# A change to a kernel

A Trainium2 kernel in raw Bass. Each change is traced through the code before it is run; then its result is given, and at the end why.

## The inputs

From the reference program:

~~~python
kernel_name = 'mk_seq_postln_d1_jaxref_r4_1d5d1b'
~~~

The reference program's inputs, by name, type and shape:

~~~text
L0_attn_hidden_states: float32 [4, 512, 512]
L0_attn_Wq: float32 [512, 1024]
L0_attn_Wk: float32 [512, 1024]
L0_attn_Wv: float32 [512, 2048]
L0_attn_Wg: float32 [512, 2048]
L0_attn_Ws: float32 [512, 1024]
L0_attn_Wo: float32 [2048, 512]
L0_attn_g_norm_weight: float32 [128]
L0_ffn_U: float32 [8, 512, 64]
L0_ffn_V: float32 [8, 64, 512]
L0_ffn_W1: float32 [512, 512]
L0_ffn_b1: float32 [512]
L0_ffn_W2: float32 [512, 8]
L0_ffn_b2: float32 [8]
~~~

## The kernel

This version passes the check below. Parts that the changes do not touch are left out, as marked.

~~~python
from contextlib import ExitStack
import concourse.bass as bass
from concourse import mybir
from concourse.alu_op_type import AluOpType as ALU
ACT = mybir.ActivationFunctionType
F32 = mybir.dt.float32
F32R = mybir.dt.float32r
AX_X = mybir.AxisListType.X
P = 128
BANK = 512
B, T, D = 4, 512, 512
H, DK, DV, M = 16, 64, 128, 64
# ... lines 13 to 17 left out
CH = T // P
CELLS = PAIRS * B
VW = 2 * DV
NT = B * CH
KR = K_EXP * R_EXP
class Cell:
    def __init__(self, j, b):
        self.j, self.b = j, b
    def shifted(self, by):
        return Cell(self.j, self.b + by)
# ... lines 28 to 30 left out
    def count(self, per_cell, k=0):
        fixed = per_cell * self.b + k
        return fixed if self.j is None else self.j * (per_cell * B) + fixed
P_USES = ["vg0", "vg1", "wo0", "wo1", "vg2", "vg3", "s", "q", "k", "a0", "a1"]
AHEAD = ("s", "q", "k", "a0", "a1")
def p_turn(cell, use):
# ... lines 37 to 47 left out
    n, before = line[at - 2] if at >= 2 else (None, None)
    return at % 2, None if n is None else (cell.shifted(n - cell.b), before)
class Carried:
    def __init__(self, nc, ctx):
        self.nc = nc
        def sb(name, shape, dt=F32):
            return ctx.enter_context(nc.sbuf_tensor(name, shape, dt))
        def sem(name):
            return ctx.enter_context(nc.semaphore(name))
# ... lines 57 to 73 left out
        with ExitStack() as early:
            def later(name, shape, dt=F32):
                return early.enter_context(nc.sbuf_tensor(name, shape, dt))
            with ExitStack() as turned:
                self.v_raw = turned.enter_context(nc.sbuf_tensor("v_raw", [P, KT, KR], F32))
# ... lines 79 to 87 left out
            self.x1t = later("x1t_hi", [P, KT, T], F32R), later("x1t_lo", [P, KT, T], F32R)
# ... lines 89 to 96 left out
    def prep_high(self, act, n):
        if n % KT == 0:
            act.wait_ge((self.v_in, self.u_in)[n // KT], 16)
        self.nc.scalar.activation(self.prep_part(n, 0), self.prep_raw(n), ACT.Copy).then_inc(self.prep_hi, 1)
# ... lines 101 to 106 left out
    def w1_high(self, act, kt):
        if kt == 0:
            act.wait_ge(self.w1_in, 16)
        self.nc.scalar.activation(self.w1[0][:, kt, :], self.w1_raw[:, kt, :], ACT.Copy).then_inc(self.w1_hi_done, 1)
# ... lines 111 to 114 left out
    def w2_high(self, act):
        act.wait_ge(self.w2_in, 16)
        act.wait_ge(self.w2_zeroed, 1)
        self.nc.scalar.activation(self.w2_pad[:, :, 0:K_EXP], self.w2_raw[:], ACT.Copy).then_inc(self.w2_hi_done, 1)
# ... lines 119 to 137 left out
    def norm1_apply(self, dve, g):
        dve.wait_ge(self.rstd1, g + 1)
        for t in range(CH):
            self.nc.vector.tensor_scalar(self.tile(g, t), self.tile(g, t), self.mv1[:, t, 0:1], self.rs1[:, t:t + 1],
                                         ALU.subtract, ALU.mult).then_inc(self.x1_done, 1)
# ... lines 143 to 148 left out
    def x_high(self, act, g, kt, bank_):
        act.wait_ge(self.x_turned, g * KT + kt + 1)
        self.nc.scalar.activation(self.x1t[0][:, kt, :], bank_[:], ACT.Copy).then_inc(self.x_hi, 1)
# ... lines 152 to 173 left out
        @block.vector
        def _(dve):
            att.vector(dve)
            ffn.vector(dve)
        @block.tensor
        def _(pe):
            att.tensor(pe)
            ffn.tensor(pe)
class Stage:
    pass
def attention(nc, whole, car, x, XT, Wq, Wk, Wv, Wg, Ws, Wo, g_norm, UT, VT, W1, b1, W2, b2):
    acc, ident, minus_half = car.acc, car.ident, car.minus_half
    ctx = ExitStack()
    with ctx:
        def sb(name, shape, dt=F32):
            return ctx.enter_context(nc.sbuf_tensor(name, shape, dt))
        def bank(name):
            return whole.enter_context(nc.psum_tensor(name, [P, BANK], F32))
        def sem(name):
            return whole.enter_context(nc.semaphore(name))
        HALF = D // 2
        B11, B21, B22, T1, T2, T3, T4 = range(7)
        A11, A12, A22, A21 = range(4)
        S1, S2, S3, S4 = range(4)
        xt_hi, xt_lo = [], []
        for b in range(B):
            xt_hi.append(sb(f"xt_hi{b}", [P, KT, T], F32R))
            xt_lo.append(sb(f"xt_lo{b}", [P, KT, T], F32R))
        wsqk_hi = sb("wsqk_hi", [P, 3, KT, P], F32R)
        wsqk_lo = sb("wsqk_lo", [P, 3, KT, P], F32R)
        wvg_hi = sb("wvg_hi", [P, KT, 2 * VW], F32R)
        wvg_lo = sb("wvg_lo", [P, KT, 2 * VW], F32R)
        wo_hi = sb("wo_hi", [P, 7, HALF], F32R)
        wo_lo = sb("wo_lo", [P, 7, HALF], F32R)
        sums = sb("sums", [P, 2, CH, P])
        a21 = sb("a21", [P, 2, P])
        raw = sb("raw", [P, 3, BANK])
# ... lines 211 to 220 stand in the diff
        hv = sb("hv", [P, CH - 1, VW])
        y = sb("y", [P, CH, 2, DV])
        k_t = sb("k_t", [P, T])
        q_t = sb("q_t", [P, T])
        with ExitStack() as product:
            yt_hi = product.enter_context(nc.sbuf_tensor("yt_hi", [P, 2, 3, P], F32R))
            yt_lo = product.enter_context(nc.sbuf_tensor("yt_lo", [P, 2, 3, P], F32R))
            s_hi, s_lo = [None, None], [None, None]
            for half in range(2):
                s_hi[half] = product.enter_context(nc.sbuf_tensor(f"s_hi{half}", [P, CH, P], F32R))
                s_lo[half] = product.enter_context(nc.sbuf_tensor(f"s_lo{half}", [P, CH, P], F32R))
        ww_t = sb("ww_t", [P, CH, 2, P])
        pz_t = sb("pz_t", [P, T])
        rz_t = sb("rz_t", [P, T])
        sb("rest", [P, CH * DV])
        ws_t = sb("ws_t", [P, CH, 2, P])
        causal = sb("causal", [P, P])
        own = sb("own", [P, 2, M])
        gn = sb("gn", [P, 2])
        top = sb("top", [P, 2 * CH])
        esum = sb("esum", [P, 2 * CH])
        esq = sb("esq", [P, 2 * CH])
        osq = sb("osq", [P, 2 * CH])
        ovar = sb("ovar", [P, 2 * CH])
        orstd = sb("orstd", [P, 2 * CH])
        PB = [bank("p0"), bank("p1")]
        TB = [bank("t0"), bank("t1")]
# ... lines 248 to 254 stand in the diff
            return OB if cell.b == CELLS else SB[0]
        x_in = [None] + [sem(f"x_in{b}") for b in range(1, B)]
        x0_in = [sem(f"x0_in{kt}") for kt in range(KT)]
        acc_in = [sem(f"acc_in{b}") for b in range(B)]
        raw_in = [sem(f"raw_in{i}") for i in range(3)]
        gn_in = sem("gn_in")
        w_hi_done = sem("w_hi_done")
        w_lo_done = sem("w_lo_done")
        wo_scaled, wo_summed, wo_hi_done = sem("wo_scaled"), sem("wo_summed"), sem("wo_hi_done")
        a21_done, s_summed, s_hi_done, s_lo_done = sem("a21_done"), sem("s_summed"), sem("s_hi_done"), sem("s_lo_done")
        m1_done, m24_done, m5_done, u2_done, c_done, a_done = (
            sem("m1_done"), sem("m24_done"), sem("m5_done"), sem("u2_done"), sem("c_done"), sem("a_done"))
        m1_read, m24_read, m5_read, u2_read, c_read = (
            sem("m1_read"), sem("m24_read"), sem("m5_read"), sem("u2_read"), sem("c_read"))
        wo_lo_done = sem("wo_lo_done")
        const_done = sem("const_done")
        own_done = sem("own_done")
        xb_zeroed = sem("xb_zeroed")
        gn_half = sem("gn_half")
# ... lines 274 to 280 stand in the diff
        weights, values = sem("weights"), sem("values")
# ... lines 282 to 293 stand in the diff
        added = sem("added")
        def tokens(c):
            return slice(c * P, (c + 1) * P)
        def load_piece(sp, J, name, i):
            slot = raw[:, i % 3, :]
            if name == "sqk":
                w = (Ws, Wq, Wk)[i]
                src = w.rearrange("(k p) n -> p k n", p=P)[:, :, bass.ds(J * P, P)]
                sp.dma_start(slot.rearrange("p (k n) -> p k n", k=KT), src).then_inc(raw_in[i % 3], 16)
            elif name == "vg":
                kt = i - 3
                for half, w in ((0, Wv), (1, Wg)):
                    src = w[kt * P:(kt + 1) * P, bass.ds(J * VW, VW)]
                    sp.dma_start(slot[:, half * VW:(half + 1) * VW], src).then_inc(raw_in[i % 3], 16)
            else:
                h = i - 7
                src = Wo[bass.ds(J * VW + h * DV, DV), :]
                sp.dma_start(slot, src).then_inc(raw_in[i % 3], 16)
        LANDED = {0: (0, 1), 3: (0, 3), 6: (0, 5), 1: (1, 1), 4: (1, 3), 7: (1, 4), 2: (2, 1), 5: (2, 3), 8: (2, 4)}
        PER_PAIR = (5, 4, 4)
        def wait_landed(eng, J, i):
            slot, k = LANDED[i]
            eng.wait_ge(raw_in[slot], J * (16 * PER_PAIR[slot]) + 16 * k)
        def name_of(i):
            return "sqk" if i < 3 else "vg" if i < 7 else "wo"
        def part(i, which):
            if i < 3:
                return (wsqk_hi, wsqk_lo)[which][:, i, :, :].rearrange("p k n -> p (k n)")
            return (wvg_hi, wvg_lo)[which][:, i - 3, :]
        bank_v0, bank_v1 = [PB[p_turn(Cell(None, CELLS - 1), use)[0]] for use in ("vg2", "vg3")]
        X1 = [bank_v0, bank_v1, TB[0], XB]
        def first(cell):
            return cell.j is None and cell.b == 0
        def sync_part(sp):
            xv = x.rearrange("b (n p) d -> b p n d", p=P)
            xtv = XT.rearrange("b (k p) t -> b p k t", p=P)
            load_piece(sp, 0, name_of(0), 0)
# ... lines 331 to 394 left out
        def cell_gpsimd(pool, cell, J=None, wo_J=None, last=False):
# ... lines 396 to 400 left out
            if not first(cell):
                sums_low(pool, cell.shifted(-1), 0)
                sums_low(pool, cell.shifted(-1), 1)
# ... lines 404 to 434 left out
        def split_high(act, J, i, release):
# ... lines 436 to 438 left out
            nc.scalar.activation(part(i, 0), raw[:, i % 3, :], ACT.Copy).then_inc(w_hi_done, 1)
        def rows_scaled(act, J):
            for i in (7, 8):
                wait_landed(act, J, i)
            for piece in row_pieces:
                nc.scalar.activation(piece, piece, ACT.Copy, scale=gn[:, 1:2]).then_inc(wo_scaled, 1)
        def rows_high(act, J, parts=range(4)):
# ... lines 446 to 449 left out
            for k in parts:
# ... lines 451 to 453 left out
                nc.scalar.activation(wo_hi[:, where, :].rearrange("p k n -> p (k n)"), src,
                                     ACT.Copy).then_inc(wo_hi_done, 1)
# ... lines 456 to 459 left out
        def queries_scalar(act, m):
            bk, _ = p_turn(m.shifted(-1), "q")
# ... lines 462 to 464 left out
            nc.scalar.activation(q_t[:], ps[:], ACT.Copy, scale=scale).then_inc(q_done, 1)
        def keys_scalar(act, m):
            bk, _ = p_turn(m.shifted(-1), "k")
            act.wait_ge(k_proj, m.count(1, 1))
            nc.scalar.activation(k_t[:], PB[bk][:], ACT.Copy).then_inc(k_done, 1)
        def values_scalar(act, cell, c):
            bk, _ = p_turn(cell, f"vg{c}")
            act.wait_ge(vg_proj, cell.count(CH, c + 1))
            nc.scalar.activation(v_tok[:, c, :], PB[bk][:, 0:VW], ACT.Copy).then_inc(v_done, 1)
            if c >= 2 or not first(cell):
                act.wait_ge(gate_done, cell.count(CH, c - 1))
            nc.scalar.activation(th[:, c % 2, :], PB[bk][:, VW:2 * VW], ACT.Tanh,
                                 scale=0.5).then_inc(th_done, 1)
        def keep_values(act, cell, c):
            act.wait_ge(hv_summed, cell.count(CH - 1, c + 1))
            nc.scalar.activation(hv[:, c, :], XB[:, P:P + VW], ACT.Copy).then_inc(hv_kept, 1)
        def y_high(act, cell, half):
            prev = cell.shifted(-1)
            act.wait_ge(y_turned, prev.count(2, half + 1))
            nc.scalar.activation(a21[:, half, :], Y_BANK[half][:, 3 * P:], ACT.Copy).then_inc(a21_done, 1)
            nc.scalar.activation(yt_hi[:, half, :, :].rearrange("p a t -> p (a t)"), Y_BANK[half][:, 0:3 * P],
                                 ACT.Copy).then_inc(yt_hi_done, 1)
        def sums_high(act, cell, half):
            act.wait_ge(s_summed, cell.shifted(-1).count(8, 4 * half + 4))
            nc.scalar.activation(s_hi[half][:], sums[:, half, :, :], ACT.Copy).then_inc(s_hi_done, 1)
        def x_high(act, b):
            for kt in range(KT):
                act.wait_ge(*((x0_in[kt], 16) if b == 0 else (x_in[b], 16)))
                nc.scalar.activation(xt_hi[b][:, kt, :], acc[:, b * CH + kt, :], ACT.Copy).then_inc(xt_hi_done, 1)
        def cell_scalar(act, cell, J=None, wo_J=None, last=False):
            nxt = cell.shifted(1)
            act.wait_ge(e_turned, cell.count(1, 1))
            nc.scalar.activation(e_tok[:, :, 1:3, :], E_BANK[:].rearrange("p (c h m) -> p c h m", c=CH, h=2),
                                 ACT.Copy).then_inc(e_tok_done, 1)
            act.wait_ge(k_turned, cell.count(1, 1))
            nc.scalar.activation(k_tok[:].rearrange("p c n -> p (c n)"), K_BANK[:, 0:(CH - 1) * P],
                                 ACT.Copy).then_inc(k_tok_done, 1)
            if J is not None:
                for i, used in ((0, s_proj), (1, q_proj), (2, k_proj)):
                    split_high(act, J, i, (used, J * B))
            if wo_J is not None and wo_J > 0:
                rows_scaled(act, wo_J)
            if last:
                for n in (0, 1):
                    car.prep_high(act, n)
            values_scalar(act, cell, 0)
            if last:
# ... lines 512 to 519 stand in the diff
            if not first(cell):
                y_high(act, cell, 1)
                sums_high(act, cell, 0)
            keep_values(act, cell, 1)
            if not first(cell):
                sums_high(act, cell, 1)
            if first(cell):
                x_high(act, 1)
            act.wait_ge(ok_less_top, cell.count(1, 1))
            flat = ok[:].rearrange("p c h m -> p (c h m)")
            nc.scalar.activation(flat, flat, ACT.Exp).then_inc(exp_done, 1)
            if cell.b == 1:
                x_high(act, 3)
            if last:
                for n in range(KT, 2 * KT):
                    car.prep_high(act, n)
            if cell.b == CELLS - 2:
                for kt in range(KT):
                    car.w1_high(act, kt)
# ... lines 539 to 546 stand in the diff
            if wo_J == 0:
                rows_high(act, 0, (0, 1))
            elif wo_J is not None:
                rows_high(act, wo_J)
            if J is not None:
                for i in range(3, 6):
                    split_high(act, J, i, (vg_proj, J * (B * CH)))
            if not last:
                slots_scalar(act, nxt)
                queries_scalar(act, nxt)
            if J is not None:
                split_high(act, J, 6, (vg_proj, J * (B * CH)))
            if not last:
                keys_scalar(act, nxt)
            if first(cell):
                rows_high(act, 0, (2, 3))
                x_high(act, 2)
            if last:
                for kt in range(KT):
                    car.x_high(act, 0, kt, X1[kt])
            for h in range(2):
                act.wait_ge(values, cell.count(2, h + 1))
                for c in range(CH):
                    g = c * 2 + h
                    nc.scalar.activation(y[:, c, h, :], O_BANK[h][:, c * DV:(c + 1) * DV],
                                         ACT.Square, accum_out=osq[:, g:g + 1]).then_inc(osq_done, 1)
        def scalar_part(act):
            split_high(act, 0, 0, None)
            x_high(act, 0)
            split_high(act, 0, 1, None)
            split_high(act, 0, 2, None)
            split_high(act, 0, 3, None)
            slots_scalar(act, Cell(None, 0))
            queries_scalar(act, Cell(None, 0))
            split_high(act, 0, 4, None)
            split_high(act, 0, 5, None)
            keys_scalar(act, Cell(None, 0))
            split_high(act, 0, 6, None)
            act.wait_ge(gn_in, 16)
            nc.scalar.activation(gn[:, 1:2], gn[:, 0:1], ACT.Copy, scale=0.5).then_inc(gn_half, 1)
# ... lines 587 to 592 left out
        def slots_vector(dve, m):
            bk, _ = p_turn(m.shifted(-1), "s")
# ... lines 595 to 597 left out
        def sums_vector(dve, m):
            dve.wait_ge(e_done, m.count(1, 1))
            e = e_t[:, m.b % 2, :]
            nc.vector.tensor_tensor_scan(rz_t[:], e, e, 0.0, ALU.add, ALU.bypass).then_inc(z_done, 1)
        def inverse_vector(dve, m):
            dve.wait_ge(z_done, m.count(1, 1))
            nc.vector.reciprocal(rz_t[:], rz_t[:]).then_inc(rz_done, 1)
        def scores_kept(dve, m, h):
            bk, _ = p_turn(m.shifted(-1), f"a{h}")
            dve.wait_ge(scores, m.count(2, h + 1))
            nc.vector.tensor_tensor(
                ws_t[:, :, h, :], PB[bk][:].rearrange("p (c t) -> p c t", c=CH),
                causal[:].rearrange("p (a t) -> p a t", a=1).broadcast_to([P, CH, P]),
                ALU.mult).then_inc(scores_masked, 1)
        def weights_kept(dve, cell, h):
            dve.wait_ge(weights, cell.count(2, h + 1))
            nc.vector.tensor_tensor(
                ww_t[:, :, h, :], SB[h][:].rearrange("p (c t) -> p c t", c=CH),
                causal[:].rearrange("p (a t) -> p a t", a=1).broadcast_to([P, CH, P]),
                ALU.mult).then_inc(weights_masked, 1)
        def gate_vector(dve, cell, c):
            bk, _ = p_turn(cell, f"vg{c}")
            dve.wait_ge(th_done, cell.count(CH, c + 1))
            if c == 0 and not first(cell):
                dve.wait_ge(y_done, cell.count(2 * CH, 0))
            nc.vector.scalar_tensor_tensor(out=gate[:, c, :], in0=th[:, c % 2, :], scalar=1.0,
                                           in1=PB[bk][:, VW:2 * VW], op0=ALU.add,
                                           op1=ALU.mult).then_inc(gate_done, 1)
        def y_vector(dve, prev):
            dve.wait_ge(orstd_done, prev.count(1, 1))
            dve.wait_ge(gate_done, prev.count(CH, CH))
            for c in range(CH):
                for h in range(2):
                    g = c * 2 + h
                    nc.vector.scalar_tensor_tensor(
                        out=y[:, c, h, :], in0=O_BANK[h][:, c * DV:(c + 1) * DV],
                        scalar=orstd[:, g:g + 1], in1=gate[:, c, h * DV:(h + 1) * DV],
                        op0=ALU.mult, op1=ALU.mult).then_inc(y_done, 1)
        def y_low(dve, cell, half):
            prev = cell.shifted(-1)
            dve.wait_ge(yt_hi_done, prev.count(2, half + 1))
            nc.vector.tensor_tensor(yt_lo[:, half, :, :].rearrange("p a t -> p (a t)"), Y_BANK[half][:, 0:3 * P],
                                    yt_hi[:, half, :, :].rearrange("p a t -> p (a t)").bitcast(F32),
                                    ALU.subtract).then_inc(yt_lo_done, 1)
        def y_sums(dve, cell, half, meanwhile=None):
            prev = cell.shifted(-1)
            blk = Y_BANK[half][:].rearrange("p (a t) -> p a t", a=CH)
            out_ = sums[:, half, :, :]
            dve.wait_ge(yt_hi_done, prev.count(2, half + 1))
            nc.vector.tensor_tensor(out_[:, S1, :], a21[:, half, :], blk[:, A22, :], ALU.add).then_inc(s_summed, 1)
            nc.vector.tensor_tensor(out_[:, S3, :], blk[:, A11, :], a21[:, half, :], ALU.subtract).then_inc(s_summed, 1)
            dve.wait_ge(s_summed, prev.count(8, 4 * half + 1))
            nc.vector.tensor_tensor(out_[:, S2, :], out_[:, S1, :], blk[:, A11, :], ALU.subtract).then_inc(s_summed, 1)
            if meanwhile is not None:
                meanwhile()
            dve.wait_ge(s_summed, prev.count(8, 4 * half + 3))
            nc.vector.tensor_tensor(out_[:, S4, :], blk[:, A12, :], out_[:, S2, :], ALU.subtract).then_inc(s_summed, 1)
        def kept(dve, cell, c, summed, done, dst, src, rows_own):
            dve.wait_ge(summed, cell.count(CH - 1, c + 1))
            nc.vector.tensor_tensor(dst, src, rows_own, ALU.mult).then_inc(done, 1)
# ... lines 658 to 660 left out
        def add_m24(dve, cell, i):
            prev = cell.shifted(-1)
            bk, _ = p_turn(cell, f"wo{i}")
            left = row_tiles(prev)[:, i, :, 0:HALF]
            if prev.b < B and i == 0:
                dve.wait_ge(acc_in[prev.b], 16)
            dve.wait_ge(m24_done, prev.count(2, i + 1))
            nc.vector.tensor_tensor(left, PB[bk][:].rearrange("p (c n) -> p c n", c=2), left, ALU.add).then_inc(m24_read, 1)
        def add_m1(dve, cell):
            prev = cell.shifted(-1)
# ... lines 671 to 674 left out
        def add_m5(dve, cell):
            prev = cell.shifted(-1)
            lower = row_tiles(prev)[:, :, 1, HALF:D]
            dve.wait_ge(m5_done, prev.count(1, 1))
            nc.vector.tensor_tensor(lower, C_BANK[:].rearrange("p (i n) -> p i n", i=2), lower, ALU.add).then_inc(m5_read, 1)
        def add_u2(dve, cell):
            prev = cell.shifted(-1)
            upper = row_tiles(prev)[:, :, 0, HALF:D]
            dve.wait_ge(u2_done, prev.count(1, 1))
            nc.vector.tensor_tensor(upper, u_bank(cell)[:].rearrange("p (i n) -> p i n", i=2), upper, ALU.add).then_inc(u2_read, 1)
        def add_c(dve, cell):
            prev = cell.shifted(-1)
            upper = row_tiles(prev)[:, :, 0, HALF:D]
            dve.wait_ge(c_done, prev.count(1, 1))
            dve.wait_ge(u2_read, prev.count(1, 1))
            nc.vector.tensor_tensor(upper, C_BANK[:].rearrange("p (i n) -> p i n", i=2), upper, ALU.add).then_inc(c_read, 1)
        def add_u3(dve, cell):
            prev = cell.shifted(-1)
            lower = row_tiles(prev)[:, :, 1, :].rearrange("p i (h n) -> p i h n", h=2)
            dve.wait_ge(a_done, prev.count(1, 1))
            dve.wait_ge(m1_read, prev.count(1, 1))
            dve.wait_ge(m5_read, prev.count(1, 1))
            nc.vector.tensor_tensor(lower, u_bank(cell)[:].rearrange("p (i a n) -> p i a n", i=2, a=1).broadcast_to([P, 2, 2, HALF]),
                                    lower, ALU.add).then_inc(added, 1)
        def x_low(dve, b, parts=range(KT)):
            for kt in parts:
                dve.wait_ge(xt_hi_done, b * KT + kt + 1)
                nc.vector.tensor_tensor(xt_lo[b][:, kt, :], acc[:, b * CH + kt, :],
                                        xt_hi[b][:, kt, :].bitcast(F32), ALU.subtract).then_inc(xt_lo_done, 1)
        def cell_vector(dve, cell, last=False):
            nxt = cell.shifted(1)
            if not first(cell):
                y_vector(dve, cell.shifted(-1))
            def keep_keys(c):
                kept(dve, cell, c, hk_summed, hk_kept, hk[:, c, :], XB[:, 0:P], own[:])
            gate_vector(dve, cell, 0)
            keep_keys(0)
            gate_vector(dve, cell, 1)
            keep_keys(1)
            if not first(cell):
                y_low(dve, cell, 0)
                y_sums(dve, cell, 0, meanwhile=lambda: keep_keys(2))
# ... lines 717 to 738 stand in the diff
                x_low(dve, 1, (2, 3))
            else:
# ... lines 741 to 748 stand in the diff
                                           op1=ALU.mult).then_inc(esq_done, 1)
            if not last:
                gate_vector(dve, cell, 2)
            if 0 < cell.b < B - 1:
                x_low(dve, cell.b + 1, (2, 3))
            if not first(cell):
                add_m5(dve, cell)
                add_u2(dve, cell)
            if last:
                car.norm1_apply(dve, 0)
                gate_vector(dve, cell, 2)
            gate_vector(dve, cell, 3)
# ... lines 761 to 766 stand in the diff
                dve.wait_ge(added, CELLS - B + 1)
                car.norm1_tile(dve, 0, 0)
                car.norm1_tile(dve, 0, 1)
            if last:
                car.x_low(dve, 0, 0, X1[0])
            else:
                slots_vector(dve, nxt)
                sums_vector(dve, nxt)
                inverse_vector(dve, nxt)
            weights_kept(dve, cell, 0)
            weights_kept(dve, cell, 1)
            if last:
                for kt in range(1, KT):
                    car.x_low(dve, 0, kt, X1[kt])
                car.w2_low(dve)
            if not last:
                scores_kept(dve, nxt, 0)
                scores_kept(dve, nxt, 1)
            if first(cell):
                x_low(dve, 2, (0, 1))
            if cell.b == CELLS - 2:
                car.norm1_tile(dve, 0, 2)
                car.norm1_tile(dve, 0, 3)
            dve.wait_ge(osq_done, cell.count(2 * CH, 2 * CH))
            dve.wait_ge(esq_done, cell.count(1, 1))
            nc.vector.scalar_tensor_tensor(out=ovar[:], in0=osq[:], scalar=1.0 / DV, in1=esq[:], op0=ALU.mult,
                                           op1=ALU.add).then_inc(ovar_done, 1)
            if cell.b == CELLS - 2:
                car.norm1_var(dve, 0)
        def vector_part(dve):
            nc.vector.memset(ident[:], 0.0).then_inc(own_done, 1)
            nc.vector.memset(causal[:], 1.0).then_inc(own_done, 1)
            nc.vector.memset(own[:], 0.0).then_inc(own_done, 1)
            nc.vector.memset(XB[:], 0.0).then_inc(xb_zeroed, 1)
            nc.vector.memset(e_tok[:], 0.0).then_inc(own_done, 1)
            nc.vector.memset(car.w2_pad[:].bitcast(F32), 0.0).then_inc(car.w2_zeroed, 1)
            dve.wait_ge(own_done, 4)
            nc.vector.memset(own[0:M, 0, :], 1.0).then_inc(own_done, 1)
            nc.vector.memset(own[M:P, 1, :], 1.0).then_inc(own_done, 1)
# ... lines 806 to 835 left out
        def feature_proj(pe, m, i, done, between=None):
            bk, before = p_turn(m.shifted(-1), "sqk"[i])
            wait_read(pe, p_read, before)
            b = m.batch
            if first(m):
# ... lines 841 to 850 left out
                for kt in range(KT):
                    if i == 0:
                        pe.wait_ge(xt_lo_done, kt + 1)
                    mm = nc.tensor.matmul(PB[bk][:], wsqk_hi[:, i, kt, :], xt_lo[b][:, kt, :], start=False,
                                          stop=(kt == KT - 1))
                mm.then_inc(done, 1)
# ... lines 857 to 863 left out
        def token_proj(pe, cell, c):
            bk, before = p_turn(cell, f"vg{c}")
            wait_read(pe, p_read, before)
            if c == 0 and first(cell):
                for kt in range(KT):
# ... lines 869 to 872 left out
                    mm = nc.tensor.matmul(PB[bk][:], xt_lo[0][:, kt, 0:P], wvg_hi[:, kt, :], start=False, stop=last_pass)
                mm.then_inc(vg_proj, 1)
                return
            if c == 0 and cell.batch == 0 and not first(cell):
                pe.wait_ge(w_lo_done, (cell.b // B) * 7 + 7)
            t = tokens(c)
# ... lines 879 to 881 left out
        def turned(bank_, blocks, done):
            for i, blk in enumerate(blocks):
                last = nc.tensor.transpose(bank_[:, i * P:(i + 1) * P], blk, ident[:])
            last.then_inc(done, 1)
        def turned_y(pe, cell, half):
            pe.wait_ge(y_done, cell.count(2 * CH, 0))
            a, b = 2 * half, 2 * half + 1
            turned(Y_BANK[half], [y[:, a, 0, :], y[:, a, 1, :], y[:, b, 1, :], y[:, b, 0, :]], y_turned)
        def row_product(out_, left, which, right, begin, done):
            hi, lo = left
            nc.tensor.matmul(out_, hi[:, which, :], wo_hi[:, right, :], start=begin, stop=True, skip_group_check=True)
            nc.tensor.matmul(out_, hi[:, which, :], wo_lo[:, right, :], start=False, stop=True, skip_group_check=True)
            mm = nc.tensor.matmul(out_, lo[:, which, :], wo_hi[:, right, :], start=False, stop=True, skip_group_check=True)
            if done is not None:
                mm.then_inc(done, 1)
        def rows_first(pe, cell):
            prev = cell.shifted(-1)
# ... lines 899 to 921 left out
        def rows_second(pe, cell):
            prev = cell.shifted(-1)
# ... lines 924 to 929 left out
        def rows_third(pe, cell):
            prev = cell.shifted(-1)
# ... lines 932 to 937 left out
        def head_blocks(banks, keys, queries, done):
            for c in range(CH):
                t = tokens(c)
                for h, own_rows in enumerate((slice(0, DK), slice(DK, P))):
                    mm = nc.tensor.matmul(banks[h][:, t], keys[own_rows, t], queries[own_rows, t],
                                          start=(c == 0), stop=True, skip_group_check=True)
                    if c == CH - 1:
                        mm.then_inc(done, 1)
        def scores_ahead(pe, m):
            pe.wait_ge(q_done, m.count(1, 1))
            pe.wait_ge(k_done, m.count(1, 1))
            head_blocks([PB[p_turn(m.shifted(-1), use)[0]] for use in ("a0", "a1")], k_t, q_t, scores)
        def slots_turned(pe, cell):
            pe.wait_ge(e_done, cell.count(1, 1))
            turned(E_BANK, [e_t[:, cell.b % 2, tokens(c)] for c in range(CH)], e_turned)
        def cell_tensor(pe, cell, last=False):
            nxt = cell.shifted(1)
            e = e_t[:, cell.b % 2, :]
            if not first(cell):
                slots_turned(pe, cell)
            turned(K_BANK, [k_t[:, tokens(c)] for c in range(CH - 1)], k_turned)
            def running_keys(c):
                if c > 0:
                    pe.wait_ge(hk_kept, cell.count(CH - 1, c))
                elif first(cell):
                    pe.wait_ge(xb_zeroed, 1)
                for h in range(2):
                    mm = nc.tensor.matmul(XB[h * DK:(h + 1) * DK, h * M:(h + 1) * M], k_tok[:, c, h * DK:(h + 1) * DK],
                                          e_tok[:, c, 1 + h, :], start=(c == 0), stop=True, skip_group_check=True)
                mm.then_inc(hk_summed, 1)
            def running_values(c):
                pe.wait_ge(v_done, cell.count(CH, c + 1))
                pe.wait_ge(hk_kept, cell.count(CH - 1, min(c + 2, CH - 1)))
                if c > 0:
                    pe.wait_ge(hv_kept, cell.count(CH - 1, c))
                for h in range(2):
                    mm = nc.tensor.matmul(XB[h * M:(h + 1) * M, P + h * DV:P + (h + 1) * DV], e_tok[:, c, 1 + h, :],
                                          v_tok[:, c, h * DV:(h + 1) * DV], start=False, stop=True, skip_group_check=True)
                mm.then_inc(hv_summed, 1)
            token_proj(pe, cell, 0)
            token_proj(pe, cell, 1)
# ... lines 979 to 1019 stand in the diff
                feature_proj(pe, nxt, 1, q_proj)
                feature_proj(pe, nxt, 2, k_proj)
            else:
                pe.wait_ge(gate_done, cell.count(CH, CH - 1))
                car.x_turn(pe, 0, 0, X1[0])
                pe.wait_ge(gate_done, cell.count(CH, CH))
                car.x_turn(pe, 0, 1, X1[1])
                pe.wait_ge(c_read, cell.count(1, 0))
                car.x_turn(pe, 0, 2, X1[2])
            pe.wait_ge(pz_t_done, cell.count(1, 1))
            pe.wait_ge(k_tok_done, cell.count(1, 1))
            pe.wait_ge(added, cell.count(1, 0))
            head_blocks(SB, e, pz_t, weights)
            pe.wait_ge(hv_kept, cell.count(CH - 1, CH - 1))
            if last:
                car.x_turn(pe, 0, 3, X1[3])
            for c in range(1, CH):
                for h in range(2):
                    rows_own = slice(h * M, (h + 1) * M)
                    nc.tensor.matmul(O_BANK[h][:, c * DV:(c + 1) * DV], pz_t[rows_own, tokens(c)],
                                     hv[rows_own, c - 1, h * DV:(h + 1) * DV], start=(c == 1), stop=True, skip_group_check=True)
            if not last:
                scores_ahead(pe, nxt)
            pe.wait_ge(v_done, cell.count(CH, CH))
            pe.wait_ge(weights_masked, cell.count(2, 2))
            for h in range(2):
                for c in range(CH):
                    mm = nc.tensor.matmul(O_BANK[h][:, c * DV:(c + 1) * DV], ww_t[:, c, h, :],
                                          v_tok[:, c, h * DV:(h + 1) * DV],
                                          start=False, stop=True, skip_group_check=True)
                mm.then_inc(values, 1)
        def tensor_part(pe):
            pe.wait_ge(const_done, 1)
            def keep_warm(n):
                for _ in range(n):
                    nc.tensor.transpose(TB[1][:, 0:P], ident[:], ident[:])
            m = Cell(None, 0)
# ... lines 1057 to 1065 left out
        def tail_turns(pe):
            turned_y(pe, Cell(None, CELLS), 0)
            turned_y(pe, Cell(None, CELLS), 1)
# ... lines 1069 to 1092 left out
        def tail_sums_first(dve):
            add_m24(dve, Cell(None, CELLS), 0)
            add_m24(dve, Cell(None, CELLS), 1)
# ... lines 1096 to 1114 left out
        stage.hidden_banks, stage.turn_banks = [SB[0], SB[1], XB, OB], [bank_v0, bank_v1]
        stage.weight_banks = [TB[1], TB[0]]
        return stage
def experts(nc, whole, car, att, out):
# ... lines 1119 to 1122 left out
    with ctx:
        def sb(name, shape, dt=F32):
            return ctx.enter_context(nc.sbuf_tensor(name, shape, dt))
        def sem(name):
            return whole.enter_context(nc.semaphore(name))
        sb("carried", [P, car.later_tiles, KT * D])
        ht, ht_hi = sb("ht", [P, KT, T]), sb("ht_hi", [P, KT, T], F32R)
# ... lines 1130 to 1133 left out
        lt = sb("lt", [P, T])
# ... lines 1135 to 1137 left out
        ht_lo, wt_lo = sb("ht_lo", [P, KT, T], F32R), sb("wt_lo", [P, CH, KT, P], F32R)
# ... lines 1139 to 1178 left out
        def scalar_part(act):
            act.wait_ge(car.small_in, 16 * (KT + 1))
            def hidden(g, n):
# ... lines 1182 to 1184 left out
                nc.scalar.activation(ht_hi[:, n, :], ht[:, n, :], ACT.Copy).then_inc(h_hi_done, 1)
            def group(g, last):
# ... lines 1187 to 1197 left out
                nc.scalar.activation(lt[:], logit_banks(g)[0][:], ACT.Copy).then_inc(lt_done, 1)
                act.wait_ge(a_less_top, g + 1)
                nc.scalar.activation(alpha[:], alpha[:], ACT.Exp).then_inc(a_exp, 1)
                for kind, k in PE_TURNS:
                    if kind == "w":
                        act.wait_ge(w_turned, g * CH + k + 1)
                        nc.scalar.activation(wt_hi[:, k, :, :].rearrange("p a t -> p (a t)"),
                                             WT[k % 2][:], ACT.Copy).then_inc(w_hi, 1)
# ... lines 1206 to 1209 left out
        def vector_part(dve):
# ... lines 1211 to 1227 left out
            def norm2(g, i, tiles):
                dve.wait_ge(rstd2, g + i + 1)
                for t in range(tiles.start, tiles.stop):
                    nc.vector.tensor_scalar(tile(g, t), tile(g, t), mv2[:, t, 0:1], rs2[:, t:t + 1],
                                            ALU.subtract, ALU.mult).then_inc(x2_done, 1)
            def group(g, last):
# ... lines 1234 to 1239 left out
                by_token = logit_banks(g)[1][:].rearrange("p (t n) -> p t n", t=CH)
                nc.vector.tensor_tensor(alpha[:], by_token[:, :, 0:K_EXP],
# ... lines 1242 to 1244 left out
                nc.vector.tensor_tensor(alpha[:], by_token[:, :, K_EXP:2 * K_EXP], alpha[:],
                                        ALU.add).then_inc(a_biased, 1)
                dve.wait_ge(a_biased, g + 1)
                nc.vector.tensor_reduce(a_top[:], alpha[:], AX_X, ALU.max).then_inc(a_topped, 1)
# ... lines 1249 to 1253 left out
                nc.vector.tensor_reduce(a_sum[:], alpha[:], AX_X, ALU.add).then_inc(a_summed, 1)
# ... lines 1255 to 1257 left out
                nc.vector.tensor_tensor(alpha[:], alpha[:],
                                        a_sum[:].rearrange("p (t a) -> p t a", a=1).broadcast_to([P, CH, K_EXP]),
                                        ALU.mult).then_inc(alpha_done, 1)
                dve.wait_ge(alpha_done, g + 1)
                def weighted(t):
                    dve.wait_ge(vx, g * CH + t + 1)
                    nc.vector.tensor_tensor(
                        w[:, t, :, :], AB[t][:].rearrange("p (k r) -> p k r", k=K_EXP),
                        alpha[:, t, :].rearrange("p (k a) -> p k a", a=1).broadcast_to([P, K_EXP, R_EXP]),
                        ALU.mult).then_inc(w_done, 1)
# ... lines 1268 to 1298 left out
        def tensor_part(pe):
# ... lines 1300 to 1306 left out
            def tokens(t):
                return slice(t * P, (t + 1) * P)
            def blocks(bank_, blks, done):
                for i, blk in enumerate(blks):
                    mm = nc.tensor.transpose(bank_[:, tokens(i)], blk, ident[:])
                mm.then_inc(done, 1)
            pe.wait_ge(car.w1_lo_done, KT)
            def hidden(g, n):
                if g > 0:
                    pe.wait_ge(added, (g - 1) * CH + n + 1)
                split_product(AB[n][:], [((w1_hi[:, kt, tokens(n)], w1_lo[:, kt, tokens(n)]),
                                          (x1t_hi[:, kt, :], x1t_lo[:, kt, :])) for kt in range(KT)], h_proj)
            def group(g, last):
# ... lines 1320 to 1330 left out
                def vx_tile(t):
# ... lines 1332 to 1334 left out
                    split_product(AB[t][:], [((x1t_hi[:, kt, tokens(t)], x1t_lo[:, kt, tokens(t)]),
# ... lines 1336 to 1342 left out
                for n in range(KT):
                    pe.wait_ge(h_lo_done, g * KT + n + 1)
                    nc.tensor.matmul(logit_banks(g)[0][:], w2_pad[:, n, :], ht_hi[:, n, :], start=(n == 0), stop=False)
                    mm = nc.tensor.matmul(logit_banks(g)[0][:], w2_pad[:, n, :], ht_lo[:, n, :], start=False, stop=(n == KT - 1))
                mm.then_inc(logits_t, 1)
# ... lines 1348 to 1373 left out
                blocks(logit_banks(g)[1], [lt[:, tokens(t)] for t in range(CH)], logits)
# ... lines 1375 to 1399 left out
_OUT = (B, T, D)
def kernel(**inputs):
# ... lines 1402 to 1407 left out
    for name in _INS:
# ... lines 1409 to 1411 left out
        if name == "L0_ffn_V":
            a = a.reshape(KR, D).T
# ... lines 1414 to 1424 left out
~~~

## The check

Each version is built for the chip and then run in the instruction-level simulator with its race detector on. The run must end, and the outputs must be finite and agree with the reference within bounds. A version can fail by a data race, a semaphore race, a deadlock, NaN or inf, wrong values, a read of memory that it has not written, or a refusal by the build. The simulator fills memory that was never written with NaN and refuses most reads of bytes that still belong to an earlier tile.

## Change 1, to the kernel above

~~~diff
--- before.py
+++ after.py
@@ -211,10 +211,10 @@
         e_t = sb("e_t", [P, 2, T])
         e_tok = sb("e_tok", [P, CH, 4, M])
         k_tok = sb("k_tok", [P, CH - 1, P])
-        rz_tok = sb("rz_tok", [P, CH, P])
+        okt = sb("okt", [P, T])
         hk = sb("hk", [P, CH - 1, P])
         ok = sb("ok", [P, CH, 2, M])
-        pz = sb("pz", [P, CH, 2, M])
+        sb("spare", [P, CH, 2, M])
         v_tok = sb("v_tok", [P, CH, VW])
         gate = sb("gate", [P, CH, VW])
         th = sb("th", [P, 2, VW])
@@ -248,7 +248,7 @@
         SB = [bank("s0"), bank("s1")]
         OB = bank("o")
         XB = bank("xb")
-        E_BANK, K_BANK, RZ_BANK, Y_BANK, PZ_BANK = TB[0], SB[1], TB[0], (TB[1], TB[0]), TB[1]
+        E_BANK, K_BANK, OK_BANK, Y_BANK, PZ_BANK = TB[0], SB[1], TB[1], (TB[1], TB[0]), TB[1]
         O_BANK = (OB, TB[1])
         C_BANK = TB[0]
         def u_bank(cell):
@@ -274,7 +274,7 @@
         xt_hi_done = sem("xt_hi_done")
         xt_lo_done = sem("xt_lo_done")
         s_proj, q_proj, k_proj, vg_proj = sem("s_proj"), sem("q_proj"), sem("k_proj"), sem("vg_proj")
-        e_turned, k_turned, rz_turned = sem("e_turned"), sem("k_turned"), sem("rz_turned")
+        e_turned, k_turned, ok_turned = sem("e_turned"), sem("k_turned"), sem("ok_turned")
         y_turned, pz_turned = sem("y_turned"), sem("pz_turned")
         scores = sem("scores")
         hk_summed, ok_summed, hv_summed = sem("hk_summed"), sem("ok_summed"), sem("hv_summed")
@@ -282,12 +282,12 @@
         s_clipped, e_done, z_done, rz_done = sem("s_clipped"), sem("e_done"), sem("z_done"), sem("rz_done")
         q_done, k_done, v_done, th_done, gate_done = (
             sem("q_done"), sem("k_done"), sem("v_done"), sem("th_done"), sem("gate_done"))
-        e_tok_done, k_tok_done, rz_tok_done = sem("e_tok_done"), sem("k_tok_done"), sem("rz_tok_done")
+        e_tok_done, k_tok_done = sem("e_tok_done"), sem("k_tok_done")
         scores_masked, weights_masked = sem("scores_masked"), sem("weights_masked")
         hk_kept, hv_kept = sem("hk_kept"), sem("hv_kept")
         ok_scaled, top_done, ok_less_top, exp_done = (
             sem("ok_scaled"), sem("top_done"), sem("ok_less_top"), sem("exp_done"))
-        pz_done, esum_done, esq_done = sem("pz_done"), sem("esum_done"), sem("esq_done")
+        esum_done, esq_done = sem("esum_done"), sem("esq_done")
         pz_t_done = sem("pz_t_done")
         osq_done, ovar_done, orstd_done = sem("osq_done"), sem("ovar_done"), sem("orstd_done")
         y_done, yt_hi_done, yt_lo_done = sem("y_done"), sem("yt_hi_done"), sem("yt_lo_done")
@@ -512,8 +512,6 @@
                 for n in (2, 3):
                     car.prep_high(act, n)
             values_scalar(act, cell, 1)
-            act.wait_ge(rz_turned, cell.count(1, 1))
-            nc.scalar.activation(rz_tok[:].rearrange("p c n -> p (c n)"), RZ_BANK[:], ACT.Copy).then_inc(rz_tok_done, 1)
             if not first(cell):
                 y_high(act, cell, 0)
             keep_values(act, cell, 0)
@@ -539,8 +537,6 @@
                 car.w2_high(act)
             values_scalar(act, cell, 2)
             values_scalar(act, cell, 3)
-            act.wait_ge(pz_turned, cell.count(1, 1))
-            nc.scalar.activation(pz_t[:], PZ_BANK[:], ACT.Copy).then_inc(pz_t_done, 1)
             keep_values(act, cell, 2)
             if wo_J == 0:
                 rows_scaled(act, wo_J)
@@ -717,22 +713,20 @@
                 y_low(dve, cell, 1)
             else:
                 keep_keys(2)
-            flat = ok[:].rearrange("p c h m -> p (c h m)")
             groups = ok[:].rearrange("p c h m -> p (c h) m")
             if first(cell):
                 x_low(dve, 1, (0, 1))
             dve.wait_ge(ok_summed, cell.count(1, 1))
-            dve.wait_ge(rz_tok_done, cell.count(1, 1))
-            nc.vector.tensor_tensor(flat, OB[:], rz_tok[:].rearrange("p c n -> p (c n)"),
-                                    ALU.mult).then_inc(ok_scaled, 1)
-            if not first(cell):
-                add_m24(dve, cell, 0)
-            dve.wait_ge(ok_scaled, cell.count(1, 1))
-            nc.vector.tensor_reduce(top[:], groups, AX_X, ALU.max).then_inc(top_done, 1)
+            dve.wait_ge(rz_done, cell.count(1, 1))
+            nc.vector.tensor_tensor(okt[:], OB[:], rz_t[:], ALU.mult).then_inc(ok_scaled, 1)
             if not first(cell):
                 y_sums(dve, cell, 1)
+                add_m24(dve, cell, 0)
+            dve.wait_ge(ok_turned, cell.count(1, 1))
+            by_token = OK_BANK[:].rearrange("p (g m) -> p g m", m=M)
+            nc.vector.tensor_reduce(top[:], by_token, AX_X, ALU.max).then_inc(top_done, 1)
             dve.wait_ge(top_done, cell.count(1, 1))
-            nc.vector.tensor_tensor(groups, groups,
+            nc.vector.tensor_tensor(groups, by_token,
                                     top[:].rearrange("p (g a) -> p g a", a=1).broadcast_to([P, 2 * CH, M]),
                                     ALU.subtract).then_inc(ok_less_top, 1)
             if first(cell):
@@ -741,8 +735,6 @@
                 add_m24(dve, cell, 1)
                 add_m1(dve, cell)
             dve.wait_ge(exp_done, cell.count(1, 1))
-            nc.vector.tensor_tensor(pz[:].rearrange("p c h m -> p (c h m)"), flat,
-                                    rz_tok[:].rearrange("p c n -> p (c n)"), ALU.mult).then_inc(pz_done, 1)
             nc.vector.tensor_reduce(esum[:], groups, AX_X, ALU.add).then_inc(esum_done, 1)
             dve.wait_ge(esum_done, cell.count(1, 1))
             nc.vector.scalar_tensor_tensor(out=esq[:], in0=esum[:], scalar=EPS, in1=esum[:], op0=ALU.mult,
@@ -761,6 +753,8 @@
             if not first(cell):
                 add_c(dve, cell)
                 add_u3(dve, cell)
+            dve.wait_ge(pz_turned, cell.count(1, 1))
+            nc.vector.tensor_tensor(pz_t[:], PZ_BANK[:], rz_t[:], ALU.mult).then_inc(pz_t_done, 1)
             if cell.b == 1:
                 x_low(dve, 3, (0, 1))
             if cell.b == CELLS - 2:
@@ -979,41 +973,40 @@
             pe.wait_ge(e_tok_done, cell.count(1, 1))
             pe.wait_ge(k_tok_done, cell.count(1, 1))
             running_keys(0)
-            pe.wait_ge(rz_done, cell.count(1, 1))
-            turned(RZ_BANK, [rz_t[:, tokens(c)] for c in range(CH)], rz_turned)
             if not first(cell):
                 turned_y(pe, cell, 0)
+                turned_y(pe, cell, 1)
             running_keys(1)
             pe.wait_ge(scores_masked, cell.count(2, 2))
             for c in range(CH):
-                if c == 2:
-                    running_values(0)
-                if c == 2 and not first(cell):
-                    pe.wait_ge(rz_tok_done, cell.count(1, 1))
-                    turned_y(pe, cell, 1)
-                if c == 2:
-                    pe.wait_ge(hv_kept, cell.count(CH - 1, 1))
-                    running_keys(2)
-                o = OB[:, c * P:(c + 1) * P]
-                if c > 0:
-                    pe.wait_ge(hk_kept, cell.count(CH - 1, c))
-                    nc.tensor.matmul(o, q_t[:, tokens(c)], hk[:, c - 1, :], start=True, stop=False)
-                nc.tensor.matmul(o.rearrange("p (h m) -> p h m", h=2), ws_t[:, c, 0, :], e_tok[:, c, 1:4:2, :],
-                                 start=(c == 0), stop=False)
-                mm = nc.tensor.matmul(o.rearrange("p (h m) -> p h m", h=2), ws_t[:, c, 1, :], e_tok[:, c, 0:3:2, :],
-                                      start=False, stop=True)
+                for h in range(2):
+                    nc.tensor.matmul(OB[h * M:(h + 1) * M, tokens(c)], e_tok[:, c, 1 + h, :], ws_t[:, c, h, :],
+                                     start=(c == 0), stop=True, skip_group_check=True)
+            running_values(0)
+            for c in (1, 2):
+                pe.wait_ge(hk_kept, cell.count(CH - 1, c))
+                nc.tensor.matmul(OB[:, tokens(c)], hk[:, c - 1, :], q_t[:, tokens(c)], start=False, stop=True,
+                                 skip_group_check=True)
+            pe.wait_ge(hv_kept, cell.count(CH - 1, 1))
+            running_keys(2)
+            pe.wait_ge(hk_kept, cell.count(CH - 1, CH - 1))
+            mm = nc.tensor.matmul(OB[:, tokens(CH - 1)], hk[:, CH - 2, :], q_t[:, tokens(CH - 1)], start=False, stop=True,
+                                  skip_group_check=True)
             mm.then_inc(ok_summed, 1)
             running_values(1)
             if not first(cell):
                 rows_first(pe, cell)
+                pe.wait_ge(s_summed, cell.shifted(-1).count(8, 4))
+            pe.wait_ge(ok_scaled, cell.count(1, 1))
+            turned(OK_BANK, [okt[:, tokens(c)] for c in range(CH)], ok_turned)
             token_proj(pe, cell, 2)
             if not first(cell):
                 rows_second(pe, cell)
             token_proj(pe, cell, 3)
             if not first(cell):
                 rows_third(pe, cell)
-            pe.wait_ge(pz_done, cell.count(1, 1))
-            turned(PZ_BANK, [pz[:, c, :, :].rearrange("p h m -> p (h m)") for c in range(CH)], pz_turned)
+            pe.wait_ge(exp_done, cell.count(1, 1))
+            turned(PZ_BANK, [ok[:, c, :, :].rearrange("p h m -> p (h m)") for c in range(CH)], pz_turned)
             running_values(2)
             if not last:
                 feature_proj(pe, nxt, 0, s_proj)
~~~

### Trace

1. The hunks in order.
 - Buffers: `rz_tok` becomes `okt` [P, T] (2048 B each); `pz` becomes an unused `spare` of the same size.
 - Banks: `RZ_BANK` (TB[0]) goes; `OK_BANK` = TB[1] comes.
 - Semaphores: `rz_turned` becomes `ok_turned`; `rz_tok_done` and `pz_done` go.
 - ACT: the `rz_tok` copy and the `pz_t` copy go.
 - DVE: `okt = OB * rz_t`; `y_sums(1)` moves ahead of `add_m24(0)`; top and subtract read `OK_BANK`; the `pz` product goes.
 - DVE: `pz_t = PZ_BANK * rz_t` is added after `add_u3`.
 - PE: no `rz_t` turn; both `turned_y` calls together; OB is built transposed; an `okt` turn is added; the pz turn reads `ok`.

2. Transposed product. `ws_t` holds keys on partitions and queries on the free axis, so lhsT `e_tok[:, c, 1 + h, :]` (64 columns) against `ws_t[:, c, h, :]` gives slots by tokens in `OB[h*M:(h+1)*M, tokens(c)]`. At c=0 the h=0 start clears quadrants 0 and 1, and the h=1 start clears 2 and 3. The Trainium skill's PSUM page makes a start clear bits only in the bank and quadrants written, so h=1 leaves h=0 alone. c=1..3 overwrite clear columns, then `hk[:, c-1, :]` adds over all 128 partitions at c=1,2,3. The algebra matches the old product transposed.

3. Normalisation. `rz_t` is slot by token, so `OB * rz_t` is the old scaled value transposed. The turn restores columns (c, h, m), and `"p (g m)"` with m=64 gives 8 groups. `esum` still sums the plain exponentials. Multiplying after the second turn equals the old `pz`. Each new DVE operation has one PSUM and one SBUF tensor, with 4-byte outputs.

4. Bank TB[1]. Could the `okt` turn strike readers of `Y_BANK[0]`? `wait_ge(s_summed, ...count(8, 4))` requires the four half-0 sums, the first of which waits for `yt_hi_done`, and `y_low(0)` stands ahead of them on DVE. The pz turn then waits for `exp_done`, which follows `ok_less_top`, the last reader of `OK_BANK`. The bank used by `add_m1` lies in left-out lines and is not guessed at.

5. Deadlock. In cell 1, PE reaches `okt`'s turn after `rows_first`. DVE ahead of its `ok_turned` wait does `y_sums(0)` with `keep_keys(2)`, `y_low(1)`, `okt`, `y_sums(1)`, `add_m24(0)`. `keep_keys(2)` needs `running_keys(2)`, which needs `hv_kept` 1 from ACT, available after `running_values(0)`. Moving `y_sums(1)` forward keeps the half-1 sums ahead of the new wait. `rows_first`'s own waits are left out; no cycle appears in printed lines.

6. Lifetime of `rz_t`. Formerly PE read it early and `rz_tok` carried the values. Now DVE reads it at `okt` and again at `pz_t`. Which writers share its bytes? `product` closes before `ww_t` is allocated, so its space is given again. Offsets from the start of `product`, per partition:
 - `yt_hi`: 2·3·128·4 = 3072 B, 0..3072; `yt_lo`: 3072..6144.
 - `s_hi0`: 6144..8192; `s_lo0`: 8192..10240; `s_hi1`: 10240..12288; `s_lo1`: 12288..14336.
 - `ww_t`: 4·2·128·4 = 4096 B, 0..4096; `pz_t`: 4096..6144; `rz_t`: 6144..8192; `rest`: 8192..10240; `ws_t`: 10240..14336.
 With released bytes taken again in order, `rz_t` is exactly `s_hi[0]`. The unused `rest` filling `s_lo0` and the exact ending of `ws_t` at 14336 agree with a deliberate overlay.

7. Does an order still part the two in cell 1? `inverse_vector` filled `rz_t` in cell 0's DVE stretch. In cell 1 ACT runs `sums_high(act, cell, 0)`: it waits for `s_summed` 4 and writes `s_hi[half][:]`. That wait is met when `y_sums(0)` ends. DVE then does `y_low(1)` and `okt[:], OB[:], rz_t[:]`. The `okt` read waits for `ok_summed` 2 and `rz_done` 2 (counts for cell 1). `y_low(1)` needs `yt_hi_done` from `y_high(1)`, which ACT issues just before `sums_high(0)`. `ok_summed` rests on `hk_kept` and `hv_kept` 1 of the cell, also before it. So nothing makes DVE wait for `s_hi_done`, and nothing makes ACT wait for `ok_scaled` before the write. The ACT write and DVE read of the same 2048 bytes are unordered.

8. The removed waits confirm this. The old ACT stream had `act.wait_ge(rz_turned, ...)` ahead of `y_high(0)`, so PE's read of `rz_t` was finished before `s_hi0` was written; both that wait and the early read are gone. The later `pz_t` read is ordered behind the overwrite, through `exp_done`, so it would also take row sums in place of reciprocals from cell 1 on. Cell 0 is untouched, since `sums_high` is skipped there.

9. The other overlays. `pz_t` over `yt_lo`: the write follows `add_u3`, which waits for `a_done`. `ws_t` over `s_hi1`: `sums_high(1)` waits for the eighth sum, which DVE issues after `okt` and its `ok_summed` wait, so the `ws_t` reads are over. Only `rz_t` is left bare.

10. Weighing. The `okt` read against the `s_hi0` write in cell 1 is met before the certain wrong `pz_t`, and it is a race between two engines that no semaphore closes. Banks and mathematics hold. The forecast is a reported data race on the bytes shared by `rz_t` and `s_hi0`; wrong values would be the consequence if it were not reported first.

Verdict before the run: it fails with a data race (chance of passing: 4 in 100).

### Result

The version read memory that it had not written, or went out of bounds.

~~~text
RuntimeError: Attempt to read data for sbuf tensor rz_t (id: 67) accessed memory that's potentially conflicting with
  - s_hi0 (line 230, 
~~~

## Trying a fix

Step 6 found this fault: `rz_t` lies on the bytes of `s_hi[0]`. The message names exactly that pair; 230 is the line of `s_hi0`, 67 is the id of `rz_t`, and the list is cut there. Steps 7 and 8 give the missing order. `rz_t` needs bytes of its own.

~~~diff
--- before.py
+++ after.py
@@ -215,5 +215,5 @@
         hk = sb("hk", [P, CH - 1, P])
         ok = sb("ok", [P, CH, 2, M])
-        sb("spare", [P, CH, 2, M])
+        rz_t = sb("rz_t", [P, T])
         v_tok = sb("v_tok", [P, CH, VW])
         gate = sb("gate", [P, CH, VW])
@@ -232,5 +232,5 @@
         ww_t = sb("ww_t", [P, CH, 2, P])
         pz_t = sb("pz_t", [P, T])
-        rz_t = sb("rz_t", [P, T])
+        sb("gap", [P, T])
         sb("rest", [P, CH * DV])
         ws_t = sb("ws_t", [P, CH, 2, P])
~~~

`rz_t` takes the 2048 unused bytes of `spare`, and `gap` keeps the overlay's offsets, so the space total is unchanged. `s_hi0` can no longer overwrite the reciprocals before `okt` or `pz_t` reads them, and DVE rewrites them only after `pz_t`. Left-out lines carry the risk: the bank that `add_m1` reads may be TB[1], and tensors loaded for the last cell may lie on the new place. The old `pz` lived there about as late, which favours a pass. Chance of passing: 85 in 100.

The patched version passed the check.

The run confirms that separate bytes for `rz_t` remove the refusal, and that neither risk named in the forecast failed the check; the bank of `add_m1` and the tensors of the last cell were guesses at left-out lines. The patched version was not run on a chip. The patch cures the fault, adds no wait and keeps the whole change. It gives up only the sharing of `rz_t` with `s_hi0` and the unused `spare`.

## Why change 1 failed

The deciding rule is the check's own: most reads of bytes that still belong to an earlier tile are refused. The late `pz_t` read waits for `pz_turned`, behind `exp_done`, and ACT issues that Exp after `sums_high(act, cell, 0)`. On every schedule it would therefore meet the bytes of the other tensor. The `okt` read is unordered with the write; the message does not say which read was refused.

Before the change, the ACT wait on `rz_turned` ended the reads of `rz_t` before the overwrite, and `rz_tok` carried the values from there.

A chip would be harmed too: from the code, `PZ_BANK` would be multiplied by the rounded block sums, in place of the reciprocals, to give `pz_t` (not run).

The trace in hindsight. Steps 6 to 8 reached the pair, the bytes and the lost protection; step 10 chose the wrong class. Step 8 had already shown that the `pz_t` read is ordered behind the overwrite "through `exp_done`", so a refusal was due at the latest there. Its words, that the read "would also take row sums in place of reciprocals", are right for a chip, but the simulator refuses the read before it gives a value.

The stated check "refuses most reads of bytes that still belong to an earlier tile", and the two tensors share an address, so that sentence applied directly. Step 10 put the unordered `okt` read first, as a reported race, assuming that the race detector speaks before the ownership check. Nothing printed supports that.

The offsets in step 6 recount correctly, and the message bears out the one that decides, `rz_t` on the bytes of `s_hi0`.

To carry over. When a change lengthens the life of a buffer placed over a closed stack's space, list every write to the tensors formerly at those bytes that can fall between the buffer's own write and its new last read. Where a semaphore chain puts such a write between the two, expect the ownership refusal, which meets most reads, rather than a race or wrong values.
